# A change to a kernel

A Trainium2 kernel in raw Bass. Each change is traced through the code before it is run; then its result is given, and at the end why.

## The inputs

From the reference program:

~~~python
kernel_name = 'mk_early_fusion_embed_d1_tok_img1024_r4_a88a71'
~~~

The reference program's inputs, by name, type and shape:

~~~text
x: float32 [8, 64, 256, 4]
x_txt: int32 [8, 128]
L0_tok_Wq_w: float32 [64, 64]
L0_tok_Wq_b: float32 [64]
L0_tok_Wk_w: float32 [64, 64]
L0_tok_Wk_b: float32 [64]
L0_tok_Wv_w: float32 [64, 64]
L0_tok_Wv_b: float32 [64]
L0_tok_w_bias: float32 [256, 256]
L0_tok_out_w: float32 [256, 256]
L0_tok_out_b: float32 [256]
L0_tok_ln_g: float32 [256]
L0_tok_ln_b: float32 [256]
L0_tok_local_mask: bool [256, 256]
L0_txt_W_E: float32 [50257, 256]
L0_attn_Wq: float32 [256, 256]
L0_attn_bq: float32 [256]
L0_attn_Wk: float32 [256, 256]
L0_attn_bk: float32 [256]
L0_attn_Wv: float32 [256, 256]
L0_attn_bv: float32 [256]
L0_attn_Wo: float32 [256, 256]
L0_attn_bo: float32 [256]
L0_attn_emb_rel_k: float32 [1, 9, 16]
L0_attn_emb_rel_v: float32 [1, 9, 16]
L0_ffn_Wg: float32 [8, 256, 256]
L0_ffn_Wu: float32 [8, 256, 256]
L0_ffn_Wd: float32 [8, 256, 256]
L0_ffn_Wr: float32 [256, 8]
L0_ffn_temperature: float32 [1]
~~~

## The kernel

This version passes the check below. Parts that the changes do not touch are left out, as marked.

~~~python
from contextlib import ExitStack
import numpy as np
import concourse.bass as bass
from concourse import mybir
F32 = mybir.dt.float32
F32R = mybir.dt.float32r
BF16 = mybir.dt.bfloat16
I32 = mybir.dt.int32
U8 = mybir.dt.uint8
ALU = mybir.AluOpType
ACT = mybir.ActivationFunctionType
AX = mybir.AxisListType.X
P = 128
NB = 8
F, L, H = 64, 256, 4
E = H * F
KT = E // P
TXT = 128
T = L + TXT
TT = T // P
IT = L // P
AH, AD = 16, 16
WIN = 4
NJ = 2 * WIN + 1
NE = 8
FI = 256
FT = FI // P
SLOTS = 6
KST = SLOTS * AD
Q_PART = [0, 0, 1, 0, 2, 1]
K_PART = [0, 1, 0, 2, 0, 1]
# ... lines 32 to 38 stand in the diff
LEAD = 4096
BAND = LEAD + (T // BL) * BPITCH + 8192
PAD = WIN
TP = T + 2 * PAD
GRP = 4
PTS = 6
VC = AD + 1
EPS = 1e-5
# ... lines 47 to 57 stand in the diff
R_DIST = 4
ZONE_LO = float(np.float32(0.5 - np.log(4.0 / 3.0)))
ZONE_HI = 0.5
CENTER = float(np.float32(1.0 / np.e))
class Signal:
    def __init__(self, sem, n, unit=1, first=0):
        self.sem, self.n, self.unit, self.first = sem, n, unit, first
    def at(self, b, k):
        return b * (self.n * self.unit) + k * self.unit + self.first
def fusion_block(nc, a, out):
# ... lines 68 to 74 left out
    def sig(name, n, unit=1, first=0):
        return Signal(sem(name), n, unit, first)
    with ctx:
        ident = sb("ident", [P, P])
        ident_b = sb("ident_b", [P, P], BF16)
# ... lines 80 to 89 left out
        bv_all = sb("bv_all", [P, E])
# ... lines 91 to 95 left out
        w_v = sb("w_v", [P, KT, E])
# ... lines 97 to 113 left out
        q_st = sb("q_st", [KST + 2, AH, T], BF16)
        k_st = sb("k_st", [KST + 2, AH, T], BF16)
        v_one = sb("v_one", [P, TT, AH, VC])
        band_w = sb("band_w", [P, TT, WD_, AH])
        band_s = sb("band_s", [P, TT, WD_, AH])
        maxima_sb = sb("maxima", [P, TT, AH])
        neg_max = sb("neg_max", [AH // 2, 2, T], BF16)
        o_sb = sb("o_sb", [P, AH // GRP, T])
        res = sb("res", [P, TT, E])
        x2_hi = sb("x2_hi", [P, KT, T], F32R)
        x2_lo = sb("x2_lo", [P, KT, T], F32R)
        wgt = sb("wgt", [P, TT, NE])
# ... lines 126 to 130 left out
        eps = sb("eps", [P, 1])
        neg_half = sb("neg_half", [P, 1])
# ... lines 133 to 139 stand in the diff
            v = Z[0:rows, start:start + n]
            names = "abcd"[:len(dims)]
            if len(dims) > 1:
                v = v.rearrange(f"p ({' '.join(names)}) -> p {' '.join(names)}",
                                **{c: d for c, d in zip(names[1:], dims[1:])})
            return v
# ... lines 146 to 158 stand in the diff
        rden = zone(2048, TT, AH)
        xn2 = zone(5600, TT, E)
        rt = [zone(6400 + 32 * i, TT, NE) for i in range(9)]
        rsum = zone(6700, TT)
        rpair = zone(6720, TT, NE, NE)
        rpair2 = zone(6920, TT, NE, NE)
# ... lines 165 to 171 stand in the diff
        O, G, U = S[:, 3], S[:, 6], S[:, 7]
        D = S[:, 4:6]
        d_parts = nc.dram_tensor("d_parts", [6, E, T], BF16, kind="Internal").ap()
        d_neg = nc.dram_tensor("d_neg", [2, 2, AH // 2, T], BF16, kind="Internal").ap()
        d_band_t = nc.dram_tensor("d_band_t", [T * ROWB], BF16, kind="Internal").ap()
        d_band_s = nc.dram_tensor("d_band_s", [BAND], F32, kind="Internal").ap()
        d_band_w = nc.dram_tensor("d_band_w", [BAND], F32, kind="Internal").ap()
        def dram(t, offset, *dims):
            return bass.AP(tensor=t.tensor, offset=offset, ap=[list(d) for d in dims])
        loaded = [sem(f"loaded{g}") for g in range(3)]
        gu_loaded = [sem(f"gu_loaded{n}") for n in range(4)]
        wd_loaded, zeroed = sem("wd_loaded"), sem("zeroed")
# ... lines 184 to 187 left out
        gu_high, gu_low, pool_consts = sem("gu_high"), sem("gu_low"), sem("pool_consts")
# ... lines 189 to 194 left out
        hid_ready = sig("hid_ready", 5)
        mix_root, ln2_root, ln3_root = sig("mix_root", 2), sig("ln2_root", 2), sig("ln3_root", 2)
# ... lines 197 to 208 stand in the diff
        neg_pe, neg_act, neg_dve = sig("neg_pe", 2), sig("neg_act", 2), sig("neg_dve", 2)
        neg_out, neg_in = sig("neg_out", 2, 16), [sig(f"neg_in{half}", 1, 16) for half in range(2)]
# ... lines 211 to 246 left out
        after = {"up": "hidden", "down": "accumulate"}
# ... lines 248 to 316 left out
        def rounds(engine, parts):
            def do(step, b, f):
                part = parts.get(step[0])
                if part is not None:
                    part(f if step[0] in LATE_STEPS else b, *step[1:])
            for s in schedule(True, False):
                do(s, 0, None)
            with engine.Fori(1, NB) as b:
                for s in schedule(True, True):
                    do(s, b, b - 1)
            for s in schedule(False, True):
                do(s, None, NB - 1)
# ... lines 329 to 334 left out
        def _(sp):
# ... lines 336 to 368 left out
            for j in range(NJ):
                rows = slice(AH * j, AH * (j + 1)) if j < P // AH else slice(0, AH)
                at = emb_v_rows0 if j < P // AH else emb_v_rows1
                groups[2].append((at[rows], dram(emb_v, j * AD, (0, AH), (1, AD))))
            def load(g):
                assert len(groups[g]) == N_LOADS[g]
                with nc.allow_non_contiguous_dma(reason="small bias and embedding columns, once"):
                    for dst, src in groups[g]:
                        sp.dma_start(dst, src).then_inc(loaded[g], 16)
            load(0)
            def mix_in(b):
# ... lines 380 to 384 left out
                if not later(b):
                    load(1)
# ... lines 387 to 396 stand in the diff
                            rows = min(P, (BAND - r0) // n)
                            rest = min(BAND - r0 - rows * n, n) if rows < P else 0
                            sp.dma_start(dram(d, r0, (n, rows), (1, n)), zero[0:rows]).then_inc(zeroed, 16)
                            if rest:
                                sp.dma_start(dram(d, r0 + rows * n, (rest, 1), (1, rest)),
                                             zero[0:1, 0:rest]).then_inc(zeroed, 16)
# ... lines 403 to 437 stand in the diff
                    sp.dma_start(
                        band_s[c * BL:(c + 1) * BL].rearrange("p i w h -> p i (w h)"),
                        dram(d_band_s, LEAD + c * BPITCH, (ROW, BL), (P // BL * BPITCH, TT), (1, ROW))
                    ).then_inc(band_s_in.sem, 16)
            def weights(b):
                sp.wait_ge(proj_pe.sem, proj_pe.at(b, 10))
                sp.wait_ge(consts, N_CONSTS)
                for n in range(4):
                    half = slice(n % 2 * NE // 2, (n % 2 + 1) * NE // 2)
# ... lines 447 to 450 left out
            def negate(b, half, seen):
# ... lines 452 to 456 left out
                sp.dma_start(q_st[KST:KST + 2, half * AH // 2:(half + 1) * AH // 2], d_neg[half]
                             ).then_inc(neg_in[half].sem, 16)
            def windows_back(b):
                sp.wait_ge(win_done.sem, win_done.at(b, WINS * AH // 2))
                for c in range(P // BL):
                    sp.dma_start(
                        dram(d_band_w, LEAD + c * BPITCH, (ROW, BL), (P // BL * BPITCH, TT), (1, ROW)),
# ... lines 464 to 467 left out
                for i in range(TT):
                    sp.dma_start(
                        rel_w[:, i].rearrange("p (j h) -> p j h", j=NJ),
                        dram(d_band_w, LEAD + (i * P) * (ROW + AH) - WIN * ROW + WIN * AH,
                             (ROW + AH, P), (ROW, NJ), (1, AH))).then_inc(relw_in.sem, 16)
# ... lines 473 to 479 stand in the diff
        @block.tensor
        def _(pe):
            def turn(dst, src, rows=P):
                return pe.transpose(dst, src, ident[0:rows, 0:rows])
            pe.wait_ge(loaded[0], 16 * N_LOADS[0])
            pe.wait_ge(ew_exp, 1)
            for si in range(IT):
                for ti in range(IT):
                    last = turn(S[:, si, ti * P:(ti + 1) * P],
                                Z[:, 1024 + ti * L + si * P:1024 + ti * L + (si + 1) * P])
                last.then_inc(ew_turned, 1)
            def mix_in(b):
# ... lines 492 to 495 left out
                for i in range(IT):
                    for h in range(H):
                        mm = pe.matmul(S[:, i, h * P:(h + 1) * P], x_in[:, i * P:(i + 1) * P, h],
                                       wkv[:], start=True, stop=True)
                    mm.then_inc(mix_pe.sem, 1)
                for h in range(H):
                    mm = pe.matmul(S[F * (h % 2):F * (h % 2) + F, 2, (h // 2) * L:(h // 2 + 1) * L],
                                   wq_t[:], x_in[:, :, h], start=True, stop=True)
                mm.then_inc(mix_pe.sem, 1)
            def mix_sums(b):
# ... lines 506 to 508 left out
                for m in range(KT):
                    for i in range(IT):
                        mm = pe.matmul(O[:, m * L:(m + 1) * L], ek[:, i, m * P:(m + 1) * P],
                                       ew_t[:, i, :], start=(i == 0), stop=(i == IT - 1))
                mm.then_inc(mix_pe.sem, 1)
                pe.wait_ge(mix_dve.sem, mix_dve.at(b, 2))
                for m in range(KT):
                    for i in range(IT):
                        mm = pe.matmul(S[:, 0, m * L:(m + 1) * L], ekv[:, i, m * P:(m + 1) * P],
                                       ew_t[:, i, :], start=(i == 0), stop=(i == IT - 1))
                mm.then_inc(mix_pe.sem, 1)
            def mix_out(b):
# ... lines 521 to 524 left out
                for i in range(IT):
# ... lines 526 to 528 left out
                    for h in range(H):
                        mm = pe.matmul(S[:, 1, i * E + h * F:i * E + (h + 1) * F],
                                       x_in[:, i * P:(i + 1) * P, h], resid[:, h, :],
                                       start=False, stop=(h == H - 1), skip_group_check=True)
                    mm.then_inc(mix_pe.sem, 1)
            def turned(src, ready, steps, done, b, bank=0):
                pe.wait_ge(ready.sem, ready.at(b, steps))
                for k in range(KT):
                    for i in range(TT):
                        last = turn(S[:, bank + k, i * P:(i + 1) * P], src[:, i, k * P:(k + 1) * P])
                    last.then_inc(done.sem, 1)
            def turn_norm(b):
                turned(xn, ln2, 3 * TT, xt_pe, b)
            banks = [S[:, 2], S[:, 0], S[:, 1], O]
            def project_qk(b):
# ... lines 544 to 546 left out
                pe.wait_ge(xt_act.sem, xt_act.at(b, 2))
                for n, (w, m) in enumerate([(w_q, 0), (w_q, 1), (w_k, 0), (w_k, 1)]):
                    for k in range(KT):
# ... lines 550 to 587 stand in the diff
                pe.wait_ge(gu_high, 4)
                pe.wait_ge(gu_low, 4)
            def negate(b, half, seen):
# ... lines 591 to 595 left out
                for i in range(TT):
                    last = turn(S[0:AH // 2, 5, i * P:(i + 1) * P],
                                maxima_sb[:, i, half * AH // 2:(half + 1) * AH // 2])
                last.then_inc(neg_pe.sem, 1)
            def negated(b, half):
                pe.wait_ge(neg_dve.sem, neg_dve.at(b, half + 1))
            def attend(b, n, seen):
# ... lines 603 to 613 left out
                for l, (h, i) in enumerate(tiles_of(n)):
                    mm = pe.matmul(S[:, 2 * (n % 3) + l, PAD:PAD + T], k_st[:, h, i * P:(i + 1) * P],
                                   q_st[:, h, :], start=True, stop=True)
                mm.then_inc(sc_pe.sem, 1)
            def values(b, g, i, seen):
# ... lines 619 to 624 left out
                for l in range(GRP):
                    h = GRP * g + l
                    mm = pe.matmul(S[32 * l:32 * l + VC, 6 + g % 2, 0:T], v_one[:, i, h, :],
                                   p_t[:, h % PTS, i, :], start=(i == 0), stop=(i == TT - 1),
                                   skip_group_check=True)
                if i == TT - 1:
                    mm.then_inc(pv_done.sem, 1)
            def turn_weights(b):
                pe.wait_ge(relw_in.sem, relw_in.at(b, TT))
                for i in range(TT):
                    last = turn(O[:, i * P:(i + 1) * P], rel_w[:, i, 0:P])
                last.then_inc(rw_pe.sem, 1)
                for i in range(TT):
                    last = turn(S[0:RJ - P, 0, i * P:(i + 1) * P], rel_w[:, i, P:RJ])
                last.then_inc(rw_pe.sem, 1)
            def turn_outputs(b):
                pe.wait_ge(o_copied.sem, o_copied.at(b, AH // GRP))
                for i in (1, 2):
                    for g in range(AH // GRP):
                        last = turn(S[:, i, g * P:(g + 1) * P], o_sb[:, g, i * P:(i + 1) * P])
                    last.then_inc(ot_pe.sem, 1)
            def rel_values(b):
# ... lines 647 to 649 left out
                last.then_inc(ot_pe.sem, 1)
# ... lines 651 to 660 left out
            def residual(b):
                pe.wait_ge(at_act.sem, at_act.at(b, 2))
                pe.wait_ge(acc_done.sem, acc_done.at(b - 1, NE * TT))
                for i in range(TT):
                    dst = D[:, i // 2, (i % 2) * E:(i % 2 + 1) * E]
                    for k in range(KT):
                        mm = pe.matmul(dst, attn_t[:, k, i * P:(i + 1) * P], w_o[:, k, :],
                                       start=(k == 0), stop=(k == KT - 1))
                    mm.then_inc(wo_pe.sem, 1)
            def turn_x2(b):
                turned(xn2, ln3, 3 * TT, x2_pe, b, 6)
            def router(b):
# ... lines 673 to 675 left out
                for i in range(TT):
                    n = 0
                    for xs, ws in ((x2_hi, wr_hi), (x2_hi, wr_lo), (x2_lo, wr_hi)):
                        for k in range(KT):
                            mm = pe.matmul(S[:, 5, i * NE:(i + 1) * NE], xs[:, k, i * P:(i + 1) * P],
                                           ws[:, k, :], start=(n == 0), stop=(n == 3 * KT - 1))
                            n += 1
                mm.then_inc(r_pe.sem, 1)
            def hidden_tile(f, n, dst, hi, lo, done, free):
# ... lines 685 to 688 left out
                for ws, xs in ((hi, x2_hi), (hi, x2_lo), (lo, x2_hi)):
                    for k in range(KT):
                        mm = pe.matmul(dst[:, 0:T], ws[:, e, k, m * P:(m + 1) * P], xs[:, k, :],
                                       start=(j == 0), stop=(j == 3 * KT - 1))
                        j += 1
                mm.then_inc(done.sem, 1)
# ... lines 695 to 698 left out
            def down(f, e, part):
# ... lines 700 to 705 left out
                for i in ((0, 1), (2,))[part]:
                    for m in range(FT):
                        mm = pe.matmul(D[:, i // 2, (i % 2) * E:(i % 2 + 1) * E],
                                       hT[:, (FT * e + m) % 3, i * P:(i + 1) * P], w_d[:, e, m, :],
# ... lines 710 to 717 stand in the diff
                        "up": up, "down": down})
        @block.scalar
        def _(act):
            act.wait_ge(wb_masked, 1)
            nc.scalar.activation(zone(1024, IT, L), zone(0, IT, L), ACT.Exp).then_inc(ew_exp, 1)
            act.wait_ge(ew_turned, IT)
            nc.scalar.activation(ew_t[:], S[:, 0:IT, 0:L], ACT.Copy).then_inc(ew_ready, 1)
            def mix_in(b):
# ... lines 726 to 733 left out
            def prepare(b):
                act.wait_ge(loaded[2], 16 * N_LOADS[2])
                nc.scalar.activation(bq4[:], bq4[:], ACT.Copy, scale=AD ** -0.5).then_inc(consts, 1)
                nc.scalar.activation(wr_hi[:], w_r[:], ACT.Copy).then_inc(wr_high, 1)
            def turn_norm(b):
                if not later(b):
                    act.wait_ge(consts, N_CONSTS)
                for k in range(KT):
                    act.wait_ge(xt_pe.sem, xt_pe.at(b, k + 1))
                    nc.scalar.activation(xn_t[:, k], S[:, k, 0:T], ACT.Copy).then_inc(xt_act.sem, 1)
            banks = [S[:, 2], S[:, 0], S[:, 1], O]
            def project_qk(b):
                for n in range(4):
                    act.wait_ge(proj_pe.sem, proj_pe.at(b, n + 1))
                    dst, bias, scale = (qf, bq4, AD ** -0.5) if n < 2 else (kf, bk1, 1.0)
# ... lines 749 to 760 stand in the diff
                    hi = (wg_hi, wu_hi)[n // 2]
                    act.wait_ge(gu_loaded[n], 16)
                    nc.scalar.activation(hi[:, n % 2 * NE // 2:(n % 2 + 1) * NE // 2], staged_w[n % 2],
                                         ACT.Copy).then_inc(gu_high, 1)
            def negate(b, half, seen):
# ... lines 766 to 770 left out
                nc.scalar.activation(neg_max[:, 0], S[0:AH // 2, 5, 0:T], ACT.Copy, scale=-1.0
                                     ).then_inc(neg_act.sem, 1)
            def attend(b, n, seen):
# ... lines 774 to 783 left out
                nc.scalar.activation(dst, S[:, c0:c0 + 2, PAD:PAD + T], ACT.Exp).then_inc(exp_done.sem, 1)
            def copy(b, g):
                act.wait_ge(pv_done.sem, pv_done.at(b, g + 1))
                nc.scalar.activation(o_sb[:, g], S[:, 6 + g % 2, 0:T], ACT.Copy).then_inc(o_copied.sem, 1)
            def turn_weights(b):
                act.wait_ge(rw_pe.sem, rw_pe.at(b, 1))
                nc.scalar.activation(rwt0, O[:, 0:T], ACT.Copy).then_inc(rw_act.sem, 1)
                act.wait_ge(rw_pe.sem, rw_pe.at(b, 2))
                nc.scalar.activation(rwt1, S[0:RJ - P, 0, 0:T], ACT.Copy).then_inc(rw_act.sem, 1)
            def turn_attn(b):
                for k in range(KT):
                    act.wait_ge(at_pe.sem, at_pe.at(b, k + 1))
                    nc.scalar.activation(attn_t[:, k], S[:, k, 0:T], ACT.Copy).then_inc(at_act.sem, 1)
            def turn_x2(b):
                for k in range(KT):
                    act.wait_ge(x2_pe.sem, x2_pe.at(b, k + 1))
                    nc.scalar.activation(x2_hi[:, k], S[:, 6 + k, 0:T], ACT.Copy).then_inc(x2_hi_done.sem, 1)
            def router(b):
                act.wait_ge(r_pe.sem, r_pe.at(b, 1))
                nc.scalar.activation(rt[0], S[:, 5, 0:TT * NE].rearrange("p (i e) -> p i e", i=TT),
# ... lines 804 to 807 left out
            def gate(f, n):
                act.wait_ge(gate_pe.sem, gate_pe.at(f, n + 1))
                if n:
# ... lines 811 to 817 stand in the diff
        def _(dve):
            dve.memset(band_w[:], 0.0).then_inc(zero_ready, 1)
# ... lines 820 to 823 left out
            dve.tensor_copy(zone(1024, IT, L), Z[:, 512:640].bitcast(U8).rearrange("p (i s) -> p i s", i=IT)
                            ).then_inc(mask_float, 1)
            dve.wait_ge(mask_float, 1)
            dve.tensor_tensor(zone(0, IT, L), zone(0, IT, L), zone(1024, IT, L), ALU.mult
# ... lines 828 to 832 left out
            def stats(b, sg, k, src, tiles):
                for i in range(tiles):
                    dve.bn_stats(stat[:, i], src(i)).then_inc(sg.sem, 1)
# ... lines 836 to 844 left out
            def mix_in(b):
# ... lines 846 to 851 left out
            def mix_sums(b):
                dve.wait_ge(mix_act.sem, mix_act.at(b, 3))
                dve.wait_ge(mix_pe.sem, mix_pe.at(b, 4))
                dve.scalar_tensor_tensor(dd.rearrange("p m t -> p (m t)"), eq.rearrange("p m t -> p (m t)"),
                                         1.0, O[:, 0:KT * L], ALU.add, ALU.mult).then_inc(mix_dve.sem, 1)
# ... lines 857 to 867 left out
            def mix_norm(b):
                norm(b, mix_dve, mix_root, mixed, lambda i: hid[:, i], IT)
            def prepare(b):
# ... lines 871 to 875 left out
                for dst, rows, n in ((rel_v0, emb_v_rows0, P), (rel_v1, emb_v_rows1, RJ - P)):
                    dve.tensor_tensor(dst[:], rows[0:n].unsqueeze(1).broadcast_to([n, AH, AD]),
                                      head_of_rel[0:n].unsqueeze(2).broadcast_to([n, AH, AD]), ALU.mult
# ... lines 879 to 883 left out
                dve.tensor_tensor(wr_lo[:], w_r[:], wr_hi[:].bitcast(F32), ALU.subtract
                                  ).then_inc(consts, 1)
                dve.tensor_copy(ident_b[:], ident[:]).then_inc(consts, 1)
            def norm_stats(b):
                dve.wait_ge(hid_ready.sem, hid_ready.at(b, 5))
# ... lines 889 to 913 stand in the diff
                dst = maxima_sb[:, i, h:h + 2] if h2 > h else maxima_sb[:, 0:2, h]
                c0 = 2 * (n % 2)
                dve.tensor_reduce(dst, S[:, c0:c0 + 2, PAD:PAD + T], AX, ALU.max).then_inc(max_done.sem, 1)
            def negate(b, half, seen):
                dve.wait_ge(neg_act.sem, neg_act.at(b, half + 1))
                dve.scalar_tensor_tensor(neg_max[:, 1], S[0:AH // 2, 5, 0:T], -1.0, neg_max[:, 0],
                                         ALU.mult, ALU.subtract).then_inc(neg_dve.sem, 1)
            def attend(b, n, seen):
# ... lines 922 to 925 left out
                for c in range(P // BL):
                    rows = slice(c * BL, (c + 1) * BL)
                    at = 2 * (n % 3) * 512 + PAD + i * P + c * BL - WIN
# ... lines 929 to 932 left out
                    dve.tensor_tensor(win, win, band, ALU.add).then_inc(sc_add.sem, 1)
            def rel_values(b):
                for n, i in enumerate((1, 2, 0)):
# ... lines 936 to 938 left out
                    dve.tensor_copy(attn[:, i], O[:, 0:E]).then_inc(att_dve.sem, 1)
                    dve.reciprocal(rden[:, i], heads[:, :, AD]).then_inc(att_dve.sem, 1)
                    dve.wait_ge(att_dve.sem, att_dve.at(b, 3 * n + 2))
                    av = attn[:, i].rearrange("p (h d) -> p h d", h=AH)
                    dve.tensor_tensor(av, av, heads[:, :, 0:AD], ALU.add).then_inc(att_mid.sem, 1)
# ... lines 944 to 946 left out
            def residual(b):
                dve.wait_ge(stored.sem, stored.at(b - 1, 1))
                dve.wait_ge(hid_bo.sem, hid_bo.at(b, 1))
                for i in range(TT):
                    dve.wait_ge(wo_pe.sem, wo_pe.at(b, max(i + 1, 2)))
                    src = D[:, i // 2, (i % 2) * E:(i % 2 + 1) * E]
                    dve.tensor_tensor(res[:, i], src, hid[:, i], ALU.add).then_inc(res_ready.sem, 1)
# ... lines 954 to 1014 left out
            def accumulate(f, e, part):
# ... lines 1016 to 1018 left out
                for i in ((0, 1), (2,))[part]:
                    dve.scalar_tensor_tensor(res[:, i], D[:, i // 2, (i % 2) * E:(i % 2 + 1) * E],
                                             wgt[:, i, e:e + 1], res[:, i], ALU.mult, ALU.add
# ... lines 1022 to 1029 stand in the diff
        def _(pool):
            for n, (dst, value) in enumerate(((one, 1.0), (eps, EPS), (neg_half, -0.5),
                                              (root_e, float(E) ** 0.5))):
                nc.gpsimd.memset(dst[:], value).then_inc(pool_consts, 1)
            nc.gpsimd.memset(v_one[:], 1.0).then_inc(pool_consts, 1)
            pool.wait_ge(pool_consts, 5)
            nc.gpsimd.memset(k_st[KST:KST + 2], 1.0).then_inc(pool_consts, 1)
            pool.wait_ge(pool_consts, 6)
            def root(b, stats, steps, done, tiles):
                pool.wait_ge(stats.sem, stats.at(b, steps))
                nc.gpsimd.tensor_tensor(rstd[:, 0:tiles], mv[:, 0:tiles, 1], eps[:].broadcast_to([P, tiles]),
                                        ALU.add).then_inc(done.sem, 1)
                pool.wait_ge(done.sem, done.at(b, 1))
                nc.gpsimd.tensor_tensor(rstd[:, 0:tiles], rstd[:, 0:tiles],
                                        neg_half[:].broadcast_to([P, tiles]), ALU.pow
                                        ).then_inc(done.sem, 1)
            def mix_in(b):
# ... lines 1047 to 1053 left out
            def mix_sums(b):
# ... lines 1055 to 1057 left out
                nc.gpsimd.tensor_tensor(hid[:, IT], txt_row[:], root_e[:].broadcast_to([P, E]), ALU.mult
# ... lines 1059 to 1061 left out
            def mix_norm(b):
                if not later(b):
                    pool.wait_ge(loaded[1], 16 * N_LOADS[1])
                for i in range(IT):
                    pool.wait_ge(mix_dve.sem, mix_dve.at(b, 5 + 2 * IT + 1 + i))
                    nc.gpsimd.tensor_tensor(hid[:, i], hid[:, i], ln_g[:], ALU.mult).then_inc(hid_ready.sem, 1)
                    pool.wait_ge(hid_ready.sem, hid_ready.at(b, 2 + 2 * i))
# ... lines 1069 to 1075 stand in the diff
                nc.gpsimd.tensor_tensor(hid[:], hid[:], bo_all[:].unsqueeze(1).broadcast_to([P, TT, E]),
                                        ALU.add).then_inc(hid_bo.sem, 1)
            def weights(b):
                for n in range(4):
                    hi, lo = ((wg_hi, wg_lo), (wu_hi, wu_lo))[n // 2]
                    half = slice(n % 2 * NE // 2, (n % 2 + 1) * NE // 2)
                    pool.wait_ge(gu_high, n + 1)
                    nc.gpsimd.tensor_tensor(lo[:, half], staged_w[n % 2], hi[:, half].bitcast(F32),
                                            ALU.subtract).then_inc(gu_low, 1)
                pool.wait_ge(gu_low, 4)
            def attend(b, n, seen):
# ... lines 1087 to 1089 left out
                if n == 2:
                    if later(b):
                        pool.wait_ge(win_out.sem, win_out.at(b - 1, 4))
                    else:
                        pool.wait_ge(zeroed, 16 * N_ZERO)
                pool.wait_ge(exp_done.sem, exp_done.at(b, n + 1))
                for c in range(P // BL):
                    rows = slice(c * BL, (c + 1) * BL)
# ... lines 1098 to 1102 left out
                    win = bass.AP(tensor=Z, offset=Z[rows].offset + slot * TT * TP + PAD + c * BL - WIN,
                                  ap=[[Z[rows].ap[0][0], BL], [TT * TP, 2], [TP + P, TT], [1, WD_]])
                    nc.gpsimd.tensor_tensor(
                        band_w[rows, :, :, 2 * pair:2 * pair + 2].rearrange("p i w h -> p h i w"), win,
                        one[rows].unsqueeze(2).unsqueeze(3).broadcast_to([BL, 2, TT, WD_]), ALU.mult
                    ).then_inc(win_done.sem, 1)
# ... lines 1109 to 1115 stand in the diff
          "L0_attn_Wv", "L0_attn_bv", "L0_attn_Wo", "L0_attn_bo", "L0_attn_emb_rel_k", "L0_attn_emb_rel_v",
          "L0_ffn_Wg", "L0_ffn_Wu", "L0_ffn_Wd", "L0_ffn_Wr", "L0_ffn_temperature"]
def kernel(**inputs):
# ... lines 1119 to 1128 left out
    data["head_of_row"] = (row[:, None, None] // AD + (P // AD) * np.arange(KT)[None, :, None]
# ... lines 1130 to 1142 left out
~~~

## The check

Each version is built for the chip and then run in the instruction-level simulator with its race detector on. The run must end, and the outputs must be finite and agree with the reference within bounds. A version can fail by a data race, a semaphore race, a deadlock, NaN or inf, wrong values, a read of memory that it has not written, or a refusal by the build. The simulator fills memory that was never written with NaN and refuses most reads of bytes that still belong to an earlier tile.

## Change 1, to the kernel above

~~~diff
--- before.py
+++ after.py
@@ -32,7 +32,8 @@
 BL = 32
 WD_ = BL + 2 * WIN
 ROW = WD_ * AH
-WB = P + 2 * WIN
+BT = 64
+WB = BT + 2 * WIN
 ROWB = WB * AH
 RJ = NJ * AH
 BPITCH = BL * ROW + BL * AH
@@ -47,11 +48,11 @@
 ITEMS = AH * TT // 2
 WINS = P // BL
 N_LOADS = (9, 4, 13 + P // AD + NJ)
-N_ZERO = 8
+N_ZERO = 7
 N_CONSTS = 8
 FILL_MIX = [("residual", 0), ("mix_in", 0), ("turn_x2", 0), ("mix_sums", 0), ("router", 1), ("mix_out", 2),
             ("router_rest", 2), ("mix_norm", 3), ("norm_stats", 2), ("turn_norm", 2), ("project_qk", 2),
-            ("project_rest", 7)]
+            ("project_rel", 1), ("project_v", 9)]
 FILL_MAXIMA = [1] * 16 + [0] * 8
 FILL_NEGATE = 3
 FILL_OUT = [("turn_outputs", 2), ("turn_weights", 3), ("rel_values", 5), ("turn_attn", 0)]
@@ -133,7 +134,7 @@
         root_e = sb("root_e", [P, 1])
         one = sb("one", [P, 1])
         spare = sb("spare", [P, 4])
-        ZF = NE * KT * FI + TT * ROWB // 2 + 832
+        ZF = 8192
         Z = sb("scratch", [P, ZF])
         def zone(start, *dims, rows=P):
             n = int(np.prod(dims))
@@ -146,13 +147,13 @@
         p_t = zone(0, PTS, TT, TP)[:, :, :, PAD:PAD + T]
         ek, ekv = zone(0, IT, E), zone(512, IT, E)
         eq, dd, y_t = zone(1024, KT, L), zone(1536, KT, L), zone(2048, KT, L)
-        xn = zone(2560, TT, E)
-        xn_t = zone(3328, KT, T)
-        qf, kf = zone(4096, KT, T), zone(4864, KT, T)
-        qr, kr = zone(0, KT, T), zone(768, KT, T)
-        rel_log = zone(5632, TT, RJ)
+        xn = zone(4928, TT, E)
+        xn_t = zone(5696, KT, T)
+        qf, kf = zone(2304, KT, T), zone(3072, KT, T)
+        rest = zone(4928, KT, T)
+        rel_log = zone(3840, TT, RJ)
         parts = [Z[:, at:at + KT * T // 2].bitcast(BF16).rearrange("p (m t) -> p m t", m=KT)
-                 for at in (1536, 1920, 6064, 6448, 6832, 7216)]
+                 for at in range(0, 6 * KT * T // 2, KT * T // 2)]
         rel_w = zone(0, TT, RJ)
         rwt0, rwt1 = zone(512, T), zone(896, T, rows=RJ - P)
         attn, attn_t = zone(1280, TT, E), zone(4800, KT, T)
@@ -165,7 +166,7 @@
         emb_k_rows = zone(7640, NJ)
         emb_v_rows0, emb_v_rows1 = zone(7656, AD), zone(7672, AD)
         staged_w = [zone(n * NE // 2 * KT * FI, NE // 2, KT, FI) for n in range(2)]
-        rel_log_b = Z[:, 7700:7700 + TT * RJ // 2].bitcast(BF16).rearrange("p (i r) -> p i r", i=TT)
+        rel_log_b = Z[:, 4272:4272 + TT * RJ // 2].bitcast(BF16).rearrange("p (i r) -> p i r", i=TT)
         BAND_AT = ZF - TT * ROWB // 2
         band_t = Z[:, BAND_AT:ZF].bitcast(BF16).rearrange("p (i w h) -> p i w h", i=TT, h=AH)
         S = ps("S", [P, 8, 512])
@@ -197,12 +198,12 @@
         ln2 = sig("ln2", 3 * TT)
         xt_pe, xt_act = sig("xt_pe", 2), sig("xt_act", 2)
         proj_pe = sig("proj_pe", 10)
-        proj_act = sig("proj_act", 8)
+        proj_act = sig("proj_act", 10)
         v_done = sig("v_done", TT)
-        split = sig("split", 8)
-        parts_out = sig("parts_out", 6, 16)
-        stacked = sig("stacked", 12, 16)
-        rel_t_out, rel_s_out = sig("rel_t_out", 1, 16), sig("rel_s_out", TT, 16)
+        split = sig("split", 6)
+        q_out, k_out = sig("q_out", 3, 16), sig("k_out", 3, 16)
+        stacked = sig("stacked", 2 * SLOTS, 16)
+        rel_t_out, rel_s_out = sig("rel_t_out", P // BT, 16), sig("rel_s_out", TT, 16)
         band_t_in, band_s_in = sig("band_t_in", 1, 16), sig("band_s_in", 4, 16)
         max_pe = sig("max_pe", ITEMS)
         max_done = sig("max_done", ITEMS)
@@ -387,10 +388,9 @@
                     load(2)
                     sp.wait_ge(zero_ready, 1)
                     zero = band_w[:].rearrange("p i w h -> p (i w h)")
-                    n = T * ROWB // (2 * P)
-                    for r0 in range(0, T * ROWB, P * n):
-                        sp.dma_start(dram(d_band_t, r0, (n, P), (1, n)), zero.bitcast(BF16)[:, 0:n]
-                                     ).then_inc(zeroed, 16)
+                    n = T * ROWB // P
+                    sp.dma_start(dram(d_band_t, 0, (n, P), (1, n)), zero.bitcast(BF16)[:, 0:n]
+                                 ).then_inc(zeroed, 16)
                     n = TT * ROW
                     for d in (d_band_s, d_band_w):
                         for r0 in range(0, BAND, P * n):
@@ -403,35 +403,46 @@
             def prepare(b):
                 sp.dma_start(w_d[:], a["L0_ffn_Wd"].rearrange("e (k p) n -> p e k n", p=P)
                              ).then_inc(wd_loaded, 16)
-            def project_rest(b):
+            def project_rel(b):
                 if not later(b):
                     sp.wait_ge(zeroed, N_ZERO * 16)
-                for n in range(6):
-                    sp.wait_ge(split.sem, split.at(b, 4 * (n // 3) + (1, 3, 4)[n % 3]))
-                    sp.dma_start(d_parts[n].rearrange("(m p) t -> p m t", p=P),
-                                 parts[n]).then_inc(parts_out.sem, 16)
-                sp.wait_ge(proj_act.sem, proj_act.at(b, 8))
-                sp.dma_start(dram(d_band_t, 0, (ROWB + AH, P), (P * ROWB, TT), (1, RJ)), rel_log_b
-                             ).then_inc(rel_t_out.sem, 16)
-                sp.wait_ge(parts_out.sem, parts_out.at(b, 6))
+                def part_out(n, done, k, out):
+                    sp.wait_ge(done.sem, done.at(b, k))
+                    sp.dma_start(d_parts[n].rearrange("(m p) t -> p m t", p=P), parts[n]
+                                 ).then_inc(out.sem, 16)
+                def stack(st, base, order):
+                    for n in range(SLOTS):
+                        sp.dma_start(
+                            st[AD * n:AD * (n + 1)],
+                            d_parts[base + order[n]].rearrange("(h d) t -> d h t", d=AD)
+                        ).then_inc(stacked.sem, 16)
+                part_out(0, proj_act, 3, q_out)
+                part_out(1, split, 2, q_out)
+                part_out(2, split, 3, q_out)
+                part_out(3, proj_act, 9, k_out)
+                sp.wait_ge(proj_act.sem, proj_act.at(b, 10))
+                for c in range(P // BT):
+                    sp.dma_start(
+                        dram(d_band_t, c * BT * ROWB, (ROWB + AH, BT), (P * ROWB, TT), (1, RJ)),
+                        rel_log_b[c * BT:(c + 1) * BT]).then_inc(rel_t_out.sem, 16)
                 if later(b):
                     sp.wait_ge(sc_pe.sem, sc_pe.at(b - 1, ITEMS))
-                for st, base, order in ((q_st, 0, Q_PART), (k_st, 3, K_PART)):
-                    for s in range(SLOTS):
-                        sp.dma_start(
-                            st[AD * s:AD * (s + 1)],
-                            d_parts[base + order[s]].rearrange("(h d) t -> d h t", d=AD)
-                        ).then_inc(stacked.sem, 16)
+                sp.wait_ge(q_out.sem, q_out.at(b, 3))
+                stack(q_st, 0, Q_PART)
+                part_out(4, split, 5, k_out)
+                part_out(5, split, 6, k_out)
+                sp.wait_ge(rel_t_out.sem, rel_t_out.at(b, P // BT))
+                sp.dma_start(band_t.rearrange("p i w h -> p i (w h)"),
+                             dram(d_band_t, 0, (ROWB, P), (P * ROWB, TT), (1, ROWB))
+                             ).then_inc(band_t_in.sem, 16)
                 for i in range(TT):
                     sp.dma_start(
                         dram(d_band_s, LEAD + (i * P) * (ROW + AH) - WIN * ROW + WIN * AH,
                              (ROW + AH, P), (ROW, NJ), (1, AH)),
                         rel_log[:, i].rearrange("p (j h) -> p j h", j=NJ)).then_inc(rel_s_out.sem, 16)
-                sp.wait_ge(rel_t_out.sem, rel_t_out.at(b, 1))
+                sp.wait_ge(k_out.sem, k_out.at(b, 3))
+                stack(k_st, 3, K_PART)
                 sp.wait_ge(rel_s_out.sem, rel_s_out.at(b, TT))
-                sp.dma_start(band_t.rearrange("p i w h -> p i (w h)"),
-                             dram(d_band_t, 0, (ROWB, P), (P * ROWB, TT), (1, ROWB))
-                             ).then_inc(band_t_in.sem, 16)
                 if later(b):
                     sp.wait_ge(sc_add.sem, sc_add.at(b - 1, 4 * ITEMS))
                 for c in range(P // BL):
@@ -473,7 +484,7 @@
             def store(f):
                 sp.wait_ge(acc_done.sem, acc_done.at(f, NE * TT))
                 sp.dma_start(out[f].rearrange("(i p) e -> p i e", p=P), res[:]).then_inc(stored.sem, 16)
-            rounds(sp, {"mix_in": mix_in, "prepare": prepare, "project_rest": project_rest,
+            rounds(sp, {"mix_in": mix_in, "prepare": prepare, "project_rel": project_rel,
                         "weights": weights, "negate": negate, "turn_weights": windows_back,
                         "store": store})
             sp.wait_ge(stored.sem, stored.at(NB - 1, 1))
@@ -550,38 +561,41 @@
                         mm = pe.matmul(banks[n][:, 0:T], w[:, k, m * P:(m + 1) * P], xn_t[:, k, :],
                                        start=(k == 0), stop=(k == KT - 1))
                     mm.then_inc(proj_pe.sem, 1)
-            def project_rest(b):
-                for i in range(TT):
-                    pe.wait_ge(proj_act.sem, proj_act.at(b, i + 1))
-                    for k in range(KT):
-                        mm = pe.matmul(banks[i][:, 0:E], xn_t[:, k, i * P:(i + 1) * P], w_v[:, k, :],
-                                       start=(k == 0), stop=(k == KT - 1))
-                    mm.then_inc(proj_pe.sem, 1)
-                pe.wait_ge(proj_act.sem, proj_act.at(b, 4))
-                for i in range(TT):
-                    if i:
-                        pe.wait_ge(v_done.sem, v_done.at(b, i))
+            def project_rel(b):
+                for i, copied in enumerate((2, 2, 4)):
+                    pe.wait_ge(proj_act.sem, proj_act.at(b, copied))
                     for m in range(KT):
-                        mm = pe.matmul(banks[(3 + i) % 4][:, 0:RJ], qf[:, m, i * P:(i + 1) * P],
+                        mm = pe.matmul(banks[i][:, 0:RJ], qf[:, m, i * P:(i + 1) * P],
                                        rel_k[:, m].rearrange("p j h -> p (j h)"),
                                        start=(m == 0), stop=(m == KT - 1))
+                    mm.then_inc(proj_pe.sem, 1)
+            def project_v(b):
+                for i in range(TT):
+                    pe.wait_ge(proj_act.sem, proj_act.at(b, 5 + i))
+                    for k in range(KT):
+                        mm = pe.matmul(banks[(3 + i) % 4][:, 0:E], xn_t[:, k, i * P:(i + 1) * P],
+                                       w_v[:, k, :], start=(k == 0), stop=(k == KT - 1))
                     mm.then_inc(proj_pe.sem, 1)
             def maxima(b, n):
                 if n == 0:
                     pe.wait_ge(stacked.sem, stacked.at(b, 2 * SLOTS))
                     pe.wait_ge(band_t_in.sem, band_t_in.at(b, 1))
                     pe.wait_ge(v_done.sem, v_done.at(b, TT))
-                    pe.wait_ge(proj_act.sem, proj_act.at(b, 7))
+                    pe.wait_ge(proj_act.sem, proj_act.at(b, 8))
                 if n >= 2:
                     pe.wait_ge(max_done.sem, max_done.at(b, n - 1))
                 for l, (h, i) in enumerate(tiles_of(n)):
                     bank = 2 * (n % 2) + l
                     pe.matmul(S[:, bank, PAD:PAD + T], q_st[0:KST, h, i * P:(i + 1) * P],
                               k_st[0:KST, h, :], start=True, stop=False, skip_group_check=True)
-                    w0, w1 = (WIN if i == 0 else 0), (WB - WIN if i == TT - 1 else WB)
-                    at = PAD + i * P - WIN
-                    mm = pe.matmul(S[:, bank, at + w0:at + w1], ident_b[:], band_t[:, i, w0:w1, h],
-                                   start=False, stop=True, skip_group_check=True)
+                    for c in range(P // BT):
+                        rows = slice(c * BT, (c + 1) * BT)
+                        first, last = i * P + c * BT == 0, i * P + (c + 1) * BT == T
+                        w0, w1 = (WIN if first else 0), (WB - WIN if last else WB)
+                        at = PAD + i * P + c * BT - WIN
+                        mm = pe.matmul(S[rows, bank, at + w0:at + w1], ident_b[rows, rows],
+                                       band_t[rows, i, w0:w1, h],
+                                       start=False, stop=True, skip_group_check=True)
                 mm.then_inc(max_pe.sem, 1)
             def weights_ready(b):
                 pe.wait_ge(wd_loaded, 16)
@@ -710,8 +724,8 @@
                                        start=(m == 0), stop=(m == FT - 1))
                 mm.then_inc(down_pe.sem, 1)
             rounds(pe, {"mix_in": mix_in, "mix_sums": mix_sums, "mix_out": mix_out,
-                        "turn_norm": turn_norm, "project_qk": project_qk, "project_rest": project_rest,
-                        "maxima": maxima, "weights_ready": weights_ready, "negate": negate,
+                        "turn_norm": turn_norm, "project_qk": project_qk, "project_rel": project_rel,
+                        "project_v": project_v, "maxima": maxima, "weights_ready": weights_ready, "negate": negate,
                         "negated": negated, "attend": attend, "values": values, "turn_weights": turn_weights,
                         "turn_outputs": turn_outputs, "rel_values": rel_values, "turn_attn": turn_attn,
                         "residual": residual, "turn_x2": turn_x2, "router": router, "gate": gate,
@@ -749,12 +763,16 @@
                     nc.scalar.activation(dst[:, n % 2], banks[n][:, 0:T], ACT.Identity,
                                          bias=bias[:, n % 2:n % 2 + 1], scale=scale
                                          ).then_inc(proj_act.sem, 1)
-            def project_rest(b):
+                    if n == 1:
+                        act.wait_ge(proj_act.sem, proj_act.at(b, 2))
+                        nc.scalar.activation(parts[0], qf, ACT.Copy).then_inc(proj_act.sem, 1)
+            def project_rel(b):
                 for i in range(TT):
-                    act.wait_ge(proj_pe.sem, proj_pe.at(b, 8 + i))
-                    nc.scalar.activation(rel_log[:, i], banks[(3 + i) % 4][:, 0:RJ], ACT.Copy
+                    act.wait_ge(proj_pe.sem, proj_pe.at(b, 5 + i))
+                    nc.scalar.activation(rel_log[:, i], banks[i][:, 0:RJ], ACT.Copy
                                          ).then_inc(proj_act.sem, 1)
-                act.wait_ge(proj_act.sem, proj_act.at(b, 7))
+                nc.scalar.activation(parts[3], kf, ACT.Copy).then_inc(proj_act.sem, 1)
+                act.wait_ge(proj_act.sem, proj_act.at(b, 8))
                 nc.scalar.activation(rel_log_b, rel_log, ACT.Copy).then_inc(proj_act.sem, 1)
             def weights(b):
                 for n in range(4):
@@ -811,7 +829,7 @@
                     act.wait_ge(h_done.sem, h_done.at(f, n))
                 nc.scalar.activation(silu[:], G[:, 0:T], ACT.Silu).then_inc(silu_done.sem, 1)
             rounds(act, {"mix_in": mix_in, "prepare": prepare, "turn_norm": turn_norm,
-                         "project_qk": project_qk, "project_rest": project_rest, "weights": weights,
+                         "project_qk": project_qk, "project_rel": project_rel, "weights": weights,
                          "negate": negate, "attend": attend, "copy": copy, "turn_weights": turn_weights,
                          "turn_attn": turn_attn, "turn_x2": turn_x2, "router": router, "gate": gate})
         @block.vector
@@ -889,25 +907,25 @@
                 stats(b, ln2, 0, lambda i: hid[:, i], TT)
             def turn_norm(b):
                 norm(b, ln2, ln2_root, lambda i: hid[:, i], lambda i: xn[:, i], TT)
-            banks = [S[:, 2], S[:, 0], S[:, 1]]
-            def project_rest(b):
-                for n, (src, rest, p3) in enumerate(((qf, qr, parts[0:3]), (kf, kr, parts[3:6]))):
-                    k = 4 * n
-                    dve.wait_ge(proj_act.sem, proj_act.at(b, 2 + 2 * n))
-                    dve.tensor_copy(p3[0], src).then_inc(split.sem, 1)
+            banks = [O, S[:, 2], S[:, 0]]
+            def project_rel(b):
+                for n, (src, p3) in enumerate(((qf, parts[0:3]), (kf, parts[3:6]))):
+                    k = 3 * n
+                    dve.wait_ge(proj_act.sem, proj_act.at(b, (3, 9)[n]))
+                    if n:
+                        dve.wait_ge(split.sem, split.at(b, k))
+                    dve.tensor_tensor(rest, src, p3[0], ALU.subtract).then_inc(split.sem, 1)
                     dve.wait_ge(split.sem, split.at(b, k + 1))
-                    dve.tensor_tensor(rest, src, p3[0], ALU.subtract).then_inc(split.sem, 1)
+                    dve.tensor_copy(p3[1], rest).then_inc(split.sem, 1)
                     dve.wait_ge(split.sem, split.at(b, k + 2))
-                    dve.tensor_copy(p3[1], rest).then_inc(split.sem, 1)
-                    dve.wait_ge(split.sem, split.at(b, k + 3))
                     dve.tensor_tensor(p3[2], rest, p3[1], ALU.subtract).then_inc(split.sem, 1)
-                    if n == 0:
-                        for i in range(TT):
-                            dve.wait_ge(proj_pe.sem, proj_pe.at(b, 5 + i))
-                            dve.tensor_tensor(v_one[:, i, :, 0:AD],
-                                              banks[i][:, 0:E].rearrange("p (h d) -> p h d", h=AH),
-                                              bv_all[:].rearrange("p (h d) -> p h d", h=AH), ALU.add
-                                              ).then_inc(v_done.sem, 1)
+            def project_v(b):
+                for i in range(TT):
+                    dve.wait_ge(proj_pe.sem, proj_pe.at(b, 8 + i))
+                    dve.tensor_tensor(v_one[:, i, :, 0:AD],
+                                      banks[i][:, 0:E].rearrange("p (h d) -> p h d", h=AH),
+                                      bv_all[:].rearrange("p (h d) -> p h d", h=AH), ALU.add
+                                      ).then_inc(v_done.sem, 1)
             def maxima(b, n):
                 dve.wait_ge(max_pe.sem, max_pe.at(b, n + 1))
                 (h, i), (h2, _) = tiles_of(n)
@@ -1022,8 +1040,8 @@
                                              ).then_inc(acc_done.sem, 1)
             rounds(dve, {"mix_in": mix_in, "mix_sums": mix_sums, "mix_out": mix_out, "mix_norm": mix_norm,
                          "prepare": prepare, "norm_stats": norm_stats, "turn_norm": turn_norm,
-                         "project_rest": project_rest, "maxima": maxima, "negate": negate,
-                         "attend": attend, "rel_values": rel_values, "residual": residual,
+                         "project_rel": project_rel, "project_v": project_v, "maxima": maxima,
+                         "negate": negate, "attend": attend, "rel_values": rel_values, "residual": residual,
                          "turn_x2": turn_x2, "router": router, "router_rest": router_rest,
                          "hidden": hidden, "accumulate": accumulate})
         @block.gpsimd
@@ -1069,7 +1087,7 @@
                     nc.gpsimd.tensor_tensor(hid[:, i], hid[:, i], ln_b[:], ALU.add).then_inc(hid_ready.sem, 1)
             def norm_stats(b):
                 root(b, ln2, 2 * TT, ln2_root, TT)
-            def project_rest(b):
+            def project_rel(b):
                 if not later(b):
                     pool.wait_ge(loaded[2], 16 * N_LOADS[2])
                 pool.wait_ge(ln2.sem, ln2.at(b, 3 * TT))
@@ -1109,7 +1127,7 @@
             def residual(b):
                 root(b, ln3, 2 * TT, ln3_root, TT)
             rounds(pool, {"mix_in": mix_in, "mix_sums": mix_sums, "mix_out": mix_out,
-                          "mix_norm": mix_norm, "norm_stats": norm_stats, "project_rest": project_rest,
+                          "mix_norm": mix_norm, "norm_stats": norm_stats, "project_rel": project_rel,
                           "weights": weights, "attend": attend, "residual": residual})
 _NAMES = ["x", "L0_tok_w_bias", "L0_tok_Wk_b", "L0_tok_Wv_b", "L0_tok_Wq_b", "L0_tok_out_w", "L0_tok_out_b",
           "L0_tok_ln_g", "L0_tok_ln_b", "L0_txt_W_E", "L0_attn_Wq", "L0_attn_bq", "L0_attn_Wk", "L0_attn_bk",
~~~

### Trace

1. The diff, hunk by hunk:
 - Constants: BT=64, WB=72, ROWB=1152, N_ZERO=7; FILL_MIX splits `project_rest` into `project_rel` and `project_v`.
 - Scratch: ZF=8192; xn, xn_t, qf, kf, rest, rel_log, parts, rel_log_b and band_t move.
 - Semaphores: proj_act 10, split 6, q_out and k_out 3 each, rel_t_out 2.
 - SP: one zeroing DMA for d_band_t; reordered part, stack and band transfers.
 - PE: rel products first in banks 2, 0, 1, then v in banks 3, 2, 0; band matmuls in 64-row halves.
 - ACT: writes parts[0] and parts[3], and rel_log earlier.
 - DVE: split chain of 3 per operand, v sums separate. Pool: a rename.

2. Scratch extents in fp32 words: parts 0–2304 (six of 384), qf 2304–3072, kf 3072–3840, rel_log 3840–4272, rel_log_b 4272–4488, xn and rest 4928–5696, xn_t 5696–6464, band_t 6464–8192 (3·1152/2=1728). The old ZF was 4096+3264+832=8192, so size is unchanged. Only xn and rest share bytes within the group. PE reads xn before xt_pe 2; DVE writes rest after proj_act 3, which follows xt_act 2. That overlap is ordered.

3. Do the new places hit older zones? xn_t overlaps xn2 (5600–6368) and rt[0], rt[1]. ACT writes xn_t after xt_pe, which follows ln2, issued by DVE after `router_rest`. qf overlaps y_t, read by PE in `mix_out` before the norm chain. band_t covers rpair and the embedding rows; SP has waited for split 6 before loading it. These close on the printed order.

4. Zeroing: band_w gives 3·40·16=1920 words, or 3840 bf16; n=384·1152/128=3456 fits. BAND=4096+12·20992+8192=264192. For each fp32 band, r0=0 gives one DMA, and r0=245760 leaves 18432: 9 rows plus rest 1152, two DMAs. That is 3+3+1=7, matching N_ZERO.

5. Skewed band: the last row of a half starts at 63·1168=73584 and ends at 73728=64·1152, exactly the half's end. Reading with pitch 1152 shifts row p by p columns. For i=0, c=0: w0=4, at=0, columns 4–72. For i=1, c=0: at=128, columns 128–200. For i=2, c=1: at=320, w1=68, end 388=PAD+T. In bounds.

6. Could the half matmuls collide? Operands start at partitions 0 and 64, and outputs at 0 and 64 of one bank. The Trainium skill's PSUM page measures a collision of row tiles in one bank × quadrant; these write different quadrants, though it also quotes a broader vendor warning for row tiles. The preceding full-array matmul completes in program order. A residual hardware concern, not an established failure.

7. proj_act on ACT: n=0 gives 1, n=1 gives 2, parts[0] gives 3, n=2 gives 4, n=3 gives 5; rel_log 6, 7, 8; parts[3] 9; rel_log_b 10. PE rel waits are `(2, 2, 4)`: i=0 uses bank 2 freed at 1, i=1 bank 0 freed at 2, i=2 bank 1 freed at 4. qf is complete at 2. For v, waits 5, 6, 7 free banks 3, 2, 0. DVE reads those at proj_pe 8, 9, 10. Maxima wait for v_done 3 and proj_act 8, which frees bank 1. PSUM reuse closes.

8. Does ACT have its own inputs ready? parts[0] reads qf after `act.wait_ge(proj_act.sem, proj_act.at(b, 2))`, so both halves have landed. rel_log_b reads rel_log after a wait for 8. Both are covered.

9. parts[3]: `nc.scalar.activation(parts[3], kf, ACT.Copy)` reads kf[:,0] (n=2, count 4) and kf[:,1] (n=3, count 5). Which wait covers count 5? The wait for 8 stands after this copy. Preceding ACT waits are proj_pe 5, 6, 7. PE posts 7 after waiting for only 4, so it covers kf[:,0]. PE's wait for 5 is in `project_v`, whose first post is proj_pe 8, and ACT does not wait for that. No wait before the copy implies that the n=3 write of kf[:,1] has completed.

10. Does ACT's queue order close it? Three rel_log copies stand between, and the queue is FIFO. The Trainium skill's VectorE page reports stale same-engine reads without a semaphore, ScalarE accumulator output included; there one intervening DVE op removed it. So stale silicon data is unlikely here, but issue order supplies no completion edge. The kernel itself waits on ACT's own results: consts before bq4 is read as bias, proj_act 2 before parts[0], 8 before rel_log_b. A detector that asks for such edges sees an unordered write and read of words 3456–3840 in every round.

11. The split chain: DVE waits 3, then 1, 2; for k it waits proj_act 9 and split 3 before rewriting rest, then 4, 5. SP sends parts[1] at split 2, parts[2] at 3, parts[4] at 5, parts[5] at 6. All covered. q_out and k_out are separate and waited at full count 3.

12. Stacking: q_st rewrite waits for sc_pe of the previous round, and q_out 3; k_st waits for k_out 3 and maxima for 12 stacks. The first-round staged_w loads over 0–4096 come after SP has waited for q_out, k_out, proj_act 10 and rel_s_out. DVE reads of qf and kf are covered by split 2 and 5. No cycle appears: each wait's producer is earlier in its own engine's step order. The schedule's fill body is left out.

13. Weighing: layout, counts, bounds and PSUM reuse hold. The remaining fault is the read of kf[:,1] in parts[3] without a wait for proj_act 5. It occurs in each round regardless of timing, and values would likely be right, so the race detector is forecast to report it first. The doubt is whether the detector credits ScalarE's queue order.

Verdict before the run: it fails with a data race (chance of passing: 30 in 100).

### Result

The version failed with a data race.

~~~text
RaceCondition: Single-core race (core 0)
READ(scratch) without proper synchronization with prior op WRITE(scratch) which is Activation instruction #14, but this READ is only synchronized with Activation instructions through #13.
Prior Instruction I-2061 : ACT Activation wait:S[proj_pe]>=4 out=[dt.float32@scratch_set+3456:[[8192, 128], [1, 384]]] in=[dt.float32@S_set+1536:[[4096, 128], [1, 384]], dt.float32@bk1_set+1:[[2, 128], [1, 1]], 1, 0] func=ActivationFunctionType.Identity  update:S[proj_act]++1
Current Instruction I-2068 : ACT Activation out=[dt.bfloat16@scratch_set+2304:[[16384, 128], [1, 768]]] in=[dt.float32@scratch_set+3072:[[8192, 128], [1, 768]], 0, 1, 0] func=ActivationFunctionType.Copy  update:S[proj_act]++1
~~~

## Why change 1 failed

Another version passed the same check. Against the failing version:

~~~diff
--- before.py
+++ after.py
@@ -771,6 +771,7 @@
                     act.wait_ge(proj_pe.sem, proj_pe.at(b, 5 + i))
                     nc.scalar.activation(rel_log[:, i], banks[i][:, 0:RJ], ACT.Copy
                                          ).then_inc(proj_act.sem, 1)
+                act.wait_ge(proj_act.sem, proj_act.at(b, 5))
                 nc.scalar.activation(parts[3], kf, ACT.Copy).then_inc(proj_act.sem, 1)
                 act.wait_ge(proj_act.sem, proj_act.at(b, 8))
                 nc.scalar.activation(rel_log_b, rel_log, ACT.Copy).then_inc(proj_act.sem, 1)
@@ -1050,9 +1051,10 @@
                                               (root_e, float(E) ** 0.5))):
                 nc.gpsimd.memset(dst[:], value).then_inc(pool_consts, 1)
             nc.gpsimd.memset(v_one[:], 1.0).then_inc(pool_consts, 1)
-            pool.wait_ge(pool_consts, 5)
+            nc.gpsimd.memset(Z[:, NE * KT * FI:4928], 0.0).then_inc(pool_consts, 1)
+            pool.wait_ge(pool_consts, 6)
             nc.gpsimd.memset(k_st[KST:KST + 2], 1.0).then_inc(pool_consts, 1)
-            pool.wait_ge(pool_consts, 6)
+            pool.wait_ge(pool_consts, 7)
             def root(b, stats, steps, done, tiles):
                 pool.wait_ge(stats.sem, stats.at(b, steps))
                 nc.gpsimd.tensor_tensor(rstd[:, 0:tiles], mv[:, 0:tiles, 1], eps[:].broadcast_to([P, tiles]),
~~~

The pair is named. I-2061 is the n=3 copy in `project_qk`: it writes `kf[:,1]`, words 3456 to 3840, and posts `proj_act` 5. I-2068, `nc.scalar.activation(parts[3], kf, ACT.Copy)`, reads words 3072 to 3840 with no wait of its own. ACT's waits before it are on `proj_pe` 5, 6 and 7. PE posts 7 after waiting only for `proj_act` 4, which covers `kf[:,0]`. PE waits for 5 in `project_v`, whose posts ACT does not await. Hence "only synchronized with Activation instructions through #13". The deciding rule comes from the message: issue order on ScalarE is not synchronization.

The passing kernel read `kf` on DVE after a wait for `proj_act` 4, when both halves were done. The repair's `act.wait_ge(proj_act.sem, proj_act.at(b, 5))` supplies the missing edge, so it cures the fault.

Harm on a chip is unclear. The Trainium skill reports stale same-engine reads without a semaphore, a ScalarE accumulator output included, but one intervening DVE op removed the DVE case. Here three ScalarE copies intervene, a case it does not measure.

The added memset of `Z[:, NE * KT * FI:4928]` likely answers a second fault (not run): on the printed zones nothing writes the `p_t` pad words 4700 to 4708 before Pool's window reads.

The trace in hindsight. The forecast was right, by the right cause. Step 9 decided it: count 5 is posted by n=3, and the PE path hands ACT only count 4. The result settles step 10's doubt: the detector gives no credit for ScalarE's queue order alone between a write and a later read of the same words.

Step 13's "layout, counts, bounds and PSUM reuse hold" likely overstates the layout. Slot 3 of `p_t` ends at 4704 and slot 4 starts there, so pads fill 4700 to 4708, between the end of `rel_log_b` at 4488 and `xn` at 4928. The old `qf`, from 4096 to 4864, covered them. Step 2 listed the extents without asking who reads the gap.

Step 12 rested partly on the left-out schedule body, and step 6's chip doubt stays open.

To carry over. When a cast moves onto the engine that produced its source, list every producing instruction and find a wait that implies the last one's count. When scratch zones move, also check which pad words the old zones were filling.
